# A change to a kernel

A Trainium2 kernel in raw Bass. Each change is traced through the code before it is run; then its result is given, and at the end why.

## The inputs

From the reference program:

~~~python
kernel_name = 'mk_gnn_ffn_d4_gnn_r8_32a928'
~~~

The reference program's inputs, by name, type and shape:

~~~text
x: float32 [256, 768]
src: int32 [4096]
dst: int32 [4096]
edge_type_3: int32 [4096]
L0_gnn_query_embs: float32 [8, 64, 768]
L0_gnn_W_rel1: float32 [3, 768, 768]
L0_gnn_W_root1: float32 [768, 768]
L0_gnn_b1: float32 [768]
L0_gnn_W_rel2: float32 [3, 768, 768]
L0_gnn_W_root2: float32 [768, 768]
L0_gnn_b2: float32 [768]
L0_gnn_Wg: float32 [768, 1536]
L0_gnn_bg: float32 [768]
L0_gnn_Wq: float32 [768, 1536]
L0_gnn_bq: float32 [768]
L0_ffn_g1: float32 [768]
L0_ffn_b1: float32 [768]
L0_ffn_g2: float32 [768]
L0_ffn_b2: float32 [768]
L0_ffn_Wr: float32 [768]
L0_ffn_br: float32 []
L0_ffn_Wq: float32 [768, 768]
L0_ffn_bq: float32 [768]
L0_ffn_Wk: float32 [768, 768]
L0_ffn_bk: float32 [768]
L0_ffn_Wv: float32 [768, 768]
L0_ffn_bv: float32 [768]
L0_ffn_Wo: float32 [768, 768]
L0_ffn_bo: float32 [768]
L0_ffn_Wm: float32 [768, 768]
L0_ffn_bm: float32 [768]
L0_ffn_W1: float32 [768, 384]
L0_ffn_bf1: float32 [384]
L0_ffn_W2: float32 [384, 768]
L0_ffn_bf2: float32 [768]
L1_gnn_W1: float32 [768, 1024]
L1_gnn_a_src1: float32 [4, 256]
L1_gnn_a_dst1: float32 [4, 256]
L1_gnn_b1: float32 [1024]
L1_gnn_g1: float32 [1024]
L1_gnn_be1: float32 [1024]
L1_gnn_Wr1: float32 [768, 1024]
L1_gnn_br1: float32 [1024]
L1_gnn_W2: float32 [1024, 768]
L1_gnn_a_src2: float32 [1, 768]
L1_gnn_a_dst2: float32 [1, 768]
L1_gnn_b2: float32 [768]
L1_gnn_g2: float32 [768]
L1_gnn_be2: float32 [768]
L1_gnn_Wr2: float32 [1024, 768]
L1_gnn_br2: float32 [768]
L1_ffn_Wr: float32 [8, 768]
L1_ffn_Wi: float32 [8, 384, 768]
L1_ffn_bi: float32 [8, 384]
L1_ffn_Wo: float32 [8, 768, 384]
L1_ffn_bo: float32 [8, 768]
L2_gnn_W1: float32 [1024, 768]
L2_gnn_att_src1: float32 [8, 128]
L2_gnn_att_dst1: float32 [8, 128]
L2_gnn_b1: float32 [1024]
L2_gnn_W2: float32 [768, 1024]
L2_gnn_att_src2: float32 [1, 768]
L2_gnn_att_dst2: float32 [1, 768]
L2_gnn_b2: float32 [768]
L2_ffn_gate_w: float32 [8, 768]
L2_ffn_gate_b: float32 [8]
L2_ffn_W1: float32 [8, 768, 768]
L2_ffn_B1: float32 [8, 768]
L2_ffn_W3: float32 [8, 768, 768]
L2_ffn_B3: float32 [8, 768]
L2_ffn_W2: float32 [8, 384, 768]
L2_ffn_B2: float32 [8, 768]
L2_ffn_Ws1: float32 [768, 768]
L2_ffn_Bs1: float32 [768]
L2_ffn_Ws3: float32 [768, 768]
L2_ffn_Bs3: float32 [768]
L2_ffn_Ws2: float32 [384, 768]
L2_ffn_Bs2: float32 [768]
L3_gnn_W: float32 [64, 64]
L3_gnn_attn_l: float32 [1, 12, 64]
L3_gnn_attn_r: float32 [1, 12, 64]
L3_gnn_W_res: float32 [64, 64]
L3_ffn_W_qkv: float32 [2304, 768]
L3_ffn_b_qkv: float32 [2304]
L3_ffn_W_gate: float32 [8, 768]
L3_ffn_b_gate: float32 [8]
L3_ffn_A: float32 [8, 16, 768]
L3_ffn_B_lora: float32 [8, 2304, 16]
L3_ffn_W_proj: float32 [768, 768]
L3_ffn_b_proj: float32 [768]
~~~

## The kernel

This version passes the check below. Parts that the changes do not touch are left out, as marked.

~~~python
from contextlib import ExitStack
import concourse.bass as bass
from concourse import mybir
P = 128
F32 = mybir.dt.float32
BF16 = mybir.dt.bfloat16
FR = mybir.dt.float32r
I32 = mybir.dt.int32
I16 = mybir.dt.int16
ALU = mybir.AluOpType
ACT = mybir.ActivationFunctionType
AX = mybir.AxisListType
N = 256
D = 768
KT = 6
NRAW = 6
TILE = 768
UNIT = 3 * TILE
NPAIR = 4
NROW = 3
BIG = -1.0e30
# ... lines 22 to 42 left out
class Queue:
    def __init__(self, sem):
        self.sem, self.count, self.items = sem, 0, []
    def do(self, fn, *after):
        self.count += 1
        self.items.append((after, fn, self.sem, 1))
        return (self.sem, self.count)
    def quiet(self, fn, *after):
        self.items.append((after, fn, None, 0))
    def dma(self, fn, sem, *after):
        self.items.append((after, fn, sem, 16))
    def emit(self, eng):
        seen = {}
        for after, fn, sem, inc in self.items:
# ... lines 57 to 61 left out
            if sem is not None:
                ins.then_inc(sem, inc)
class Bank:
    def __init__(self, t):
        self.t, self.free = t, ()
class Slot:
    def __init__(self, ap, sem):
        self.ap, self.sem, self.loads, self.free = ap, sem, 0, ()
def build(nc, dr, out, dbg=None):
    ctx = ExitStack()
    with ctx:
        def sb(name, n, dt=F32):
            return ctx.enter_context(nc.sbuf_tensor(name, [P, n], dt))
# ... lines 75 to 78 left out
        ring = [Slot(sb(f"w{i}", UNIT), newsem(f"s_w{i}")) for i in range(NRAW)]
        WH, WL = sb("WH", NPAIR * TILE, FR), sb("WL", NPAIR * TILE, FR)
        rows = [Slot(sb(f"r{i}", 1024), newsem(f"s_r{i}")) for i in range(NROW)]
        X = sb("X", 1536)
        XN = sb("XN", 1536)
        XTt = sb("XT", 1536)
        cp = sb("cp", NCOL)
        Cn = sb("Cn", 512)
        NM = sb("NM", 512)
        C1 = sb("C1", 512)
        NM1 = sb("NM1", 512)
        AhTt = sb("AhT", 1536)
# ... lines 91 to 96 stand in the diff
        s_x, s_c, s_e, s_q, s_f, s_out, s_dbg = (newsem(n) for n in (
            "s_x", "s_c", "s_e", "s_q", "s_f", "s_out", "s_dbg"))
        V, S, G, T, L = Queue(s_v), Queue(s_s), Queue(s_g), Queue(s_t), Queue(None)
        L2 = S
        x3 = X[:, :].rearrange("p (m f) -> p m f", m=2)
        xn3 = XN[:, :].rearrange("p (m f) -> p m f", m=2)
        XT = XTt[:, :].rearrange("p (k n) -> p k n", k=KT)
        AhT = AhTt[:, :].rearrange("p (r k n) -> p r k n", r=3, k=2)
        Cn3, NM3, C13, NM13 = (t[:, :].rearrange("p (m s) -> p m s", m=2) for t in (Cn, NM, C1, NM1))
        def col(name, i=0, n=None):
            a, w = COLS[name]
            return cp[:, a + i:a + i + (w - i if n is None else n)]
        ident = col("ident")
        sm_at = [0]
        def small(n):
            a = sm_at[0]
            sm_at[0] += n
            assert sm_at[0] <= 2560, sm_at[0]
            return SM[:, a:a + n]
        def wk(_at, **kw):
            n = 1
            for v in kw.values():
                n *= v
            names = list(kw)
            v = WK[:, _at:_at + n]
            if len(names) == 1:
                return v
            return v.rearrange("p (%s) -> p %s" % (" ".join(names), " ".join(names)),
                               **{k: kw[k] for k in names[:-1]})
        turn = [0, 0]
        def load(name, index, unit):
            s = ring[turn[0] % NRAW]
            turn[0] += 1
            src = dr[name] if index is None else dr[name][index]
            w = min(UNIT, src.shape[1] - unit * UNIT)
            src = src[:, unit * UNIT:unit * UNIT + w]
            L.dma(lambda e, s=s, src=src, w=w: e.dma_start(s.ap[:, 0:w], src), s.sem, *s.free)
            s.loads += 1
            s.tok = (s.sem, 16 * s.loads)
# ... lines 136 to 140 left out
        class Stream:
            def __init__(self, names, split=True, after=(), low=None):
                self.todo, self.tiles, self.at, self.split, self.after = [], [], 0, split, tuple(after)
                self.unit, self.low = None, low or V
                npair[0] += npair[0] % 2
                for name, index in names:
                    n = dr[name].shape[-1] // TILE
                    self.todo += [(name, index, j, n) for j in range(n)]
            def make(self):
                name, index, j, n = self.todo[len(self.tiles)]
                if j % 3 == 0:
                    self.unit = load(name, index, j // 3)
                u, o = self.unit, (j % 3) * TILE
                t = Tile()
                t.unit, t.last, t.raw, t.tok = u, j % 3 == 2 or j == n - 1, u.ap[:, o:o + TILE], u.tok
                if self.split:
                    i = npair[0] % NPAIR
                    npair[0] += 1
                    t.pair = i
                    h, l = WH[:, i * TILE:(i + 1) * TILE], WL[:, i * TILE:(i + 1) * TILE]
                    a = S.do(lambda e: e.activation(h, t.raw, ACT.Copy), u.tok, *pairs_free[i], *self.after)
                    a = self.low.do(lambda e: e.tensor_tensor(l, t.raw, h, ALU.subtract), a)
                    t.h, t.l, t.tok = h, l, a
                    if t.last:
                        u.free = (a,)
                self.tiles.append(t)
            def get(self, n=1):
                if self.split:
                    while len(self.tiles) < min(len(self.todo), self.at + NPAIR):
                        self.make()
                else:
                    while len(self.tiles) < self.at + n:
                        self.make()
                r = self.tiles[self.at:self.at + n]
                self.at += n
                return r
            def prime(self):
                if self.split:
                    while len(self.tiles) < min(len(self.todo), NPAIR - 1):
                        self.make()
            def done(self, tiles, tok):
                for t in tiles:
                    if self.split:
                        pairs_free[t.pair] = (tok,)
                    elif t.last:
                        t.unit.free = (tok,)
        def parts(w_is_left, wh, wl, x):
            if wl is None:
                return [(wh, x)] if w_is_left else [(x, wh)]
            xh, xl = x
            if w_is_left:
                return [(wh, xh), (wh, xl), (wl, xh)]
            return [(xh, wh), (xh, wl), (xl, wh)]
        def gemm_T(st, nf, kt, xs, after, evac):
            toks = []
            for f in range(nf):
                (t,) = st.get()
                b = bank()
                n = 256
                pr_ = []
                for k in range(kt):
                    if st.split:
                        pr_ += parts(True, t.h[:, k * P:(k + 1) * P], t.l[:, k * P:(k + 1) * P], xs(k))
                        n = xs(k)[0].shape[-1]
                    else:
                        pr_ += parts(True, t.raw[:, k * P:(k + 1) * P], None, xs(k))
                        n = xs(k).shape[-1]
                tk = mm(b, b.t[:, 0:n], pr_, [t.tok, *after])
                st.done([t], tk)
                r = evac(f, b.t[:, 0:n], tk)
                b.free = (r,)
                toks.append(r)
            return toks, tk
        def gemm_N(st, kt, xs, after, evac, nn=768, extra=None, more=None):
# ... lines 215 to 217 left out
            for c in range(0, nn, step):
# ... lines 219 to 221 left out
                for m in range(2):
# ... lines 223 to 226 left out
                    pr_ = []
                    for k in range(kt):
# ... lines 229 to 232 left out
                        ms = slice(m * P, (m + 1) * P)
                        i = tl[0].pair
                        wh = view(WH[:, i * TILE:(i + len(tl)) * TILE])
                        wl = view(WL[:, i * TILE:(i + len(tl)) * TILE])
# ... lines 237 to 241 left out
                    if h + w == 512 or last:
                        c0 = c - h
# ... lines 244 to 248 left out
        def load_row(name, width, parts=None):
            s = rows[turn[1] % NROW]
            turn[1] += 1
            if parts is None:
                L.dma(lambda e, s=s: e.dma_start(s.ap[:, 0:width], dr[name].partition_broadcast(P)), s.sem, *s.free)
            else:
                L.dma(lambda e, s=s: e.dma_start(s.ap[0:parts, 0:width], dr[name]), s.sem, *s.free)
            s.loads += 1
            s.tok = (s.sem, 16 * s.loads)
            return s
        bt = [0]
        def bank():
            b = banks[bt[0] % 8]
            bt[0] += 1
            return b
        def mm(b, o, pairs, after, first=True, last=True):
            n = len(pairs)
            tok = None
            for i, pr_ in enumerate(pairs):
                l, r = pr_[0], pr_[1]
                a = tuple(after) + tuple(b.free) if i == 0 else ()
                a += tuple(pr_[2:])
                fn = lambda e, l=l, r=r, st=(i == 0 and first), sp=(i == n - 1 and last): e.matmul(
                    o, l, r, start=st, stop=sp, skip_group_check=not (first and last))
                if i == n - 1:
                    tok = T.do(fn, *a)
                else:
                    T.quiet(fn, *a)
            return tok
# ... lines 278 to 281 left out
        def copy(o, i, *after):
            ev[0] += 1
            if ev[0] % 2:
                return S.do(lambda e: e.activation(o, i, ACT.Copy), *after)
            return V.do(lambda e: e.tensor_copy(o, i), *after)
        def act(o, i, f, *after, bias=0.0, scale=1.0, accum=None):
            kw = dict(bias=bias, scale=scale)
            if accum is not None:
                kw["accum_out"] = accum
            return S.do(lambda e: e.activation(o, i, f, **kw), *after)
        def tt(o, a, b, op, *after, q=None):
            return (q or V).do(lambda e: e.tensor_tensor(o, a, b, op), *after)
        def ts(o, a, s1, s2, op0, op1, *after, q=None):
            if op1 is None:
                return (q or V).do(lambda e: e.tensor_scalar(o, a, s1, None, op0), *after)
            return (q or V).do(lambda e: e.tensor_scalar(o, a, s1, s2, op0, op1), *after)
        def stt(o, a, s, b, op0, op1, *after):
            return V.do(lambda e: e.scalar_tensor_tensor(out=o, in0=a, scalar=s, in1=b, op0=op0, op1=op1), *after)
        def red(o, a, op, *after, negate=None):
# ... lines 301 to 307 stand in the diff
            sts = [small(12), small(12)]
            for m in range(2):
                for c in range(2):
                    t = V.do(lambda e, m=m, c=c: e.bn_stats(
                        sts[m][:, 6 * c:6 * c + 6], src[:, m, c * half:(c + 1) * half]), *per_tile(after, m))
# ... lines 313 to 321 stand in the diff
            bs = [bank() for _ in range(kt // 2)]
            for m in range(2):
                for k in range(kt):
                    b, h = bs[k // 2], (k % 2) * 256
                    t = tr(b, b.t[:, h + m * P:h + (m + 1) * P], src[:, m, k * P:(k + 1) * P], per_tile(after, m))
                    if m and k % 2:
                        b.tok = t
            toks = []
            for k in range(0, kt, 2):
                b = bs[k // 2]
                if evac2 is not None:
                    r = evac2(k, b.t[:, :].rearrange("p (k n) -> p k n", k=2), b.tok)
                    b.free = (r,)
                    toks.append(r)
                elif evac is not None:
                    r = [evac(k + h, b.t[:, h * 256:h * 256 + 256], b.tok) for h in range(2)]
                    b.free = tuple(r)
                    toks += r
                else:
                    t = copy(dst[:, k:k + 2, :], b.t[:, :].rearrange("p (k n) -> p k n", k=2), b.tok, *dst_free)
                    b.free = (t,)
                    toks += [t, t]
            return toks
        def lin_node(lhs, after, w, wtok, n, evac, extra=None):
            toks, t = [], None
            for m in range(2):
                for c0 in range(0, n, 512):
                    c1 = min(n, c0 + 512)
                    b = bank()
                    o = b.t[:, 0:c1 - c0]
                    pairs = [(l[:, m * P:(m + 1) * P], r[:, c0:c1]) for l, r in zip(lhs, w)]
                    if extra is not None:
                        pairs.append(extra(m, c0, c1))
                    t = mm(b, o, pairs, tuple(after) + tuple(wtok))
                    r = evac(m, c0, c1, o, t)
                    b.free = (r,)
                    toks.append(r)
            return toks, t
        def lin_T(w, f, rhs, after, n=256):
            b = bank()
            o = b.t[:, 0:n]
# ... lines 363 to 368 stand in the diff
        def to_split(k, p, t, *after):
            return split(XSv[:, 0, k, :], XSv[:, 1, k, :], p, t, *after)
        def xs_split(k):
            return XSv[:, 0, k, :], XSv[:, 1, k, :]
        def pair(lt, *more):
            return ([lt[0], *more], [lt[1], *more])
        def tiles(v, k):
            return [v[:, i, :] for i in range(k)]
        MARKS.append(("adj", len(T.items)))
        ei = wk(16640, a=96).bitcast(I32)
        L.dma(lambda e: e.dma_start(ei, dr["edges"]), s_e)
        L.dma(lambda e: e.dma_start(x3, dr["x"].rearrange("(m p) f -> p m f", p=P)), s_x)
        L.dma(lambda e: e.dma_start(cp[:, :], dr["cols"]), s_c)
        ctok = (s_c, 16)
        qT = wk(0, k=6, n=512)
        L.dma(lambda e: e.dma_start(wk(0, n=3072), dr["queries"]), s_q)
        lt = ln(x3, xn3, D, [(s_x, 16), ctok])
        xtt = to_T(xn3, KT, XT, pair(lt, ctok))
        qh, ql = (v[:, :].rearrange("p (k n) -> p k n", k=6) for v in (AS, XS))
        sq = Stream([("Wgq", None)], after=[(s_q, 16)], low=G)
# ... lines 389 to 401 left out
        for c in range(NEDGE_T):
# ... lines 403 to 405 left out
            for j in range(6):
                fn = lambda e, j=j, u=u, c=c: e.matmul(
# ... lines 408 to 442 left out
        nmt = ts(NM[:, :], Cn[:, :], 0.0, BIG, ALU.is_equal, ALU.mult, ctot)
# ... lines 444 to 446 left out
        c1t = ts(NM1[:, :], C1[:, :], 0.0, BIG, ALU.is_equal, ALU.mult, t)
# ... lines 448 to 651 left out
        xt = to_nodes(r, lambda c, p, t: tt(x3[:, :, c], x3[:, :, c], p, ALU.add, t))
        ndbg = [0]
        dbg_after = []
        def snapshot(toks):
            if dbg is None:
                return []
            i = ndbg[0]
            ndbg[0] += 1
            L.dma(lambda e: e.dma_start(dbg[i].rearrange("(m p) f -> p m f", p=P), x3), s_dbg, *toks)
            return [(s_dbg, 16 * ndbg[0])]
        xt = list(xt) + snapshot(xt)
# ... lines 663 to 720 left out
        st = Stream([("f0Wq", None), ("f0Wk", None), ("f0Wv", None)], after=xt)
        st.prime()
        lt = ln(x3, xn3, D, xt)
# ... lines 724 to 727 left out
            def f(k, p, t):
                t = act(nT[:, k, :], p, ACT.Identity, t, bias=col(be, k, 1), scale=col(g, k, 1))
                nt.append(t)
                split(XSv[:, 0, k, :], XSv[:, 1, k, :], nT[:, k, :], t)
                return t
            return f
        nt = []
        to_T(HN, KT, nT, pair(lt2), evac=affine_split("f0g1", "f0b1"))
        ns = (V.sem, V.count)
# ... lines 737 to 740 left out
        zb.free = (srt,)
        qA, kA = wk(3072, k=6, n=256), wk(4608, k=6, n=256)
        vA = wk(6144, m=2, f=768)
        qk, _ = gemm_T(st, 6, 6, xs_split, [ns], lambda f, p, t: act(
            qA[:, f, :], p, ACT.Identity, t, bias=col("f0bq", f, 1)))
# ... lines 746 to 750 left out
        b.free = (t,)
# ... lines 752 to 765 left out
        a, _ = gemm_T(st, 6, 6, xs_split, [ns], lambda f, p, t: act(
            kA[:, f, :], p, ACT.Identity, t, bias=col("f0bk", f, 1)))
# ... lines 768 to 775 left out
        b.free = (mrt,)
# ... lines 777 to 781 left out
        b.free = (mtt,)
        rb = load_row("f0bv", 768)
        vt, vlast = gemm_N(st, 6, xs_split, [ns],
                           lambda m, c0, c1, p, t: tt(vA[:, m, c0:c1], p, rb.ap[:, c0:c1], ALU.add, t, rb.tok))
        rb.free = tuple(vt)
# ... lines 787 to 811 left out
        st = Stream([("f0Wom", None), ("f0W12", None)])
        rb = load_row("f0bom", 768, parts=2)
        hx = wk(0, m=2, f=768)
        toks = []
        ob = {}
        for c in range(0, 768, 256):
# ... lines 818 to 821 left out
            for part in range(2):
                if part:
                    to = st.get(2)
                src = (lambda k: xs_split(k)) if part == 0 else (lambda k: (GSv[:, 0, k, :], GSv[:, 1, k, :]))
                i = to[0].pair
                wh = WH[:, i * TILE:(i + 2) * TILE].rearrange("p (t k c) -> p t k c", t=2, k=6)
                wl = WL[:, i * TILE:(i + 2) * TILE].rearrange("p (t k c) -> p t k c", t=2, k=6)
                for m in range(2):
                    b = ob[m]
                    pr_ = []
                    for k in range(6):
                        x = src(k)
                        ms = slice(m * P, (m + 1) * P)
# ... lines 835 to 839 left out
                    for q, pp in enumerate(pr_):
                        fn = lambda e, pp=pp, o=o, a=(part == 0 and q == 0), z=(part == 1 and q == n - 1): e.matmul(
                            o, pp[0], pp[1], start=a, stop=z, skip_group_check=True)
                        aft = [*pp[2:]]
# ... lines 844 to 849 left out
                    if part and (h + 256 == 512 or c == 512):
                        c0 = c - h
# ... lines 852 to 855 left out
        rb.free = (t,)
        ot = toks
        lt = ln(hx, xn3, D, ot)
        nt = []
        to_T(xn3, KT, nT, pair(lt, t), evac=affine_split("f0g2", "f0b2"))
        ns = (V.sem, V.count)
        gtmp = wk(3072, k=3, n=256)
        GH = [GS[:, 1536 * i:1536 * (i + 1)].rearrange("p (a k n) -> p a k n", a=2, k=3) for i in range(2)]
        def gelu_split(i, bias, *free):
            def f(k, p, t):
                t = act(gtmp[:, k, :], p, ACT.Gelu, t, bias=bias(k))
                return split(GH[i][:, 0, k, :], GH[i][:, 1, k, :], gtmp[:, k, :], t, *free)
            return f
        gt, _ = gemm_T(st, 3, 6, xs_split, [ns], gelu_split(0, lambda k: col("f0bf1", k, 1)))
        rb = load_row("f0bf2", 768)
        t = tt(x3, x3, hx, ALU.add, *ot)
        t = tt(x3, x3, rb.ap[:, 0:768].unsqueeze(1).broadcast_to((P, 2, 768)), ALU.add, t, rb.tok)
        rb.free = (t,)
        xt, t = gemm_N(st, 3, lambda k: (GH[0][:, 0, k, :], GH[0][:, 1, k, :]), gt, lambda m, c0, c1, p, tk, t=t: tt(
            x3[:, m, c0:c1], x3[:, m, c0:c1], p, ALU.add, tk, t))
# ... lines 876 to 893 stand in the diff
                    t = tt(t4, x4, r4, ALU.mult, *after, row.tok, *([t] if t else []))
                    t = red(a[:, m, :], t4, ALU.add, t)
# ... lines 896 to 904 stand in the diff
            mx = small(2 * H).rearrange("p (m h) -> p m h", m=2)
            for h0 in range(0, H, 2):
                h1 = min(H, h0 + 2)
                b = bank()
                for h in range(h0, h1):
                    for k in range(2):
                        t = tr(b, b.t[:, (h - h0) * 256 + k * P:(h - h0) * 256 + (k + 1) * P],
                               asr[:, k, h:h + 1].broadcast_to((P, P)), (ast, adt))
                for h in range(h0, h1):
                    for m in range(2):
                        r = ttr(E[:, m, h, :], b.t[:, (h - h0) * 256:(h - h0 + 1) * 256], NMm[:, m, :], ALU.add,
                                ALU.max, 3.0 * BIG, mx[:, m, h:h + 1], t, *cmt)
                b.free = (r,)
            if during is not None:
                during()
            b1, b2, den = (small(2 * H).rearrange("p (m h) -> p m h", m=2) for _ in range(3))
            t = tt(mx, mx, ads, ALU.add, r)
            t = stt(mx, mx, 0.2, mx, ALU.mult, ALU.max, t)
            t2 = stt(b2, ads, 0.2, mx, ALU.mult, ALU.subtract, t)
# ... lines 924 to 927 left out
            toks = []
# ... lines 929 to 948 left out
            def agg(h):
# ... lines 950 to 955 left out
                for m in range(2):
                    for c0 in range(0, C, 512):
                        c1 = min(C, c0 + 512)
# ... lines 959 to 964 left out
                        if j == per - 1 or h == H - 1:
                            q = o_evac(m, h - j, h + 1, c0, c1, b.t[:, 0:j * C + c1 - c0], den[:, m, :], (t, dt))
                            b.free = (q,)
                            toks.append(q)
                pfree[h % 3] = (t,)
            for h in range(H + 2):
                if h < H:
                    soft(h)
                if 1 <= h < H + 1:
                    turn_p(h - 1)
                if h >= 2:
                    agg(h - 2)
            return toks, t
        def scale_evac(dst, C):
            def f(m, h0, h1, c0, c1, p, den, toks):
                if c1 - c0 < C:
                    return V.do(lambda e: e.tensor_scalar(dst[:, m, c0:c1], p, den[:, h0:h0 + 1], None, ALU.mult),
                                *toks)
                n = h1 - h0
                return tt(dst[:, m, h0 * C:h1 * C].rearrange("p (h c) -> p h c", h=n),
# ... lines 985 to 1013 stand in the diff
                o += [ups[i], downs[i - 1]]
            return o + [downs[n - 1]]
        def to_XS(lt, keep=False):
            def evac2(k, p, t):
                if keep:
                    r = copy(XT[:, k:k + 2, :], p, t)
                    split(XSv[:, 0, k:k + 2, :], XSv[:, 1, k:k + 2, :], XT[:, k:k + 2, :], r)
                    return r
                return split(XSv[:, 0, k:k + 2, :], XSv[:, 1, k:k + 2, :], p, t)
            r = to_T(xn3, KT, XT, pair(lt), evac2=evac2)
            return [*r, (V.sem, V.count)]
        MARKS.append(("L1gnn", len(T.items)))
# ... lines 1026 to 1078 stand in the diff
            q = small(2 * n * n).rearrange("p (m e j) -> p m e j", m=2, e=n)
            sel = small(2 * n).rearrange("p (m e) -> p m e", m=2)
            for m in range(2):
                vj = val[:, m, :].unsqueeze(1).broadcast_to((P, n, n))
                ve = val[:, m, :].unsqueeze(2).broadcast_to((P, n, n))
                a = tt(q[:, m, :, :], vj, ve, ALU.is_equal, t)
                a = tt(q[:, m, :, :], q[:, m, :, :], lt8[:, 0:n, 0:n], ALU.mult, a)
                b = tt(g[:, m, :, :], vj, ve, ALU.is_gt, t)
                b = tt(g[:, m, :, :], g[:, m, :, :], q[:, m, :, :], ALU.add, a, b)
                b = red(sel[:, m, :], g[:, m, :, :], ALU.add, b)
            return sel, ts(sel, sel, 2.0, None, ALU.is_lt, None, b)
        def gate_logits(wname, xT, xtt):
            b = bank()
            wvw = col(wname).rearrange("p (k e) -> p k e", k=6)
            for m in range(2):
                t = mm(b, b.t[:, 8 * m:8 * m + 8],
                       [(xT[:, k, m * P:(m + 1) * P], wvw[:, k, :]) for k in range(6)], xtt)
# ... lines 1096 to 1115 left out
        st = Stream(ups_downs(8, [("f1Wi", e) for e in range(8)], [("f1Wo", e) for e in range(8)]), after=xt)
        st.prime()
        lt = ln(x3, xn3, D, xt)
        xtt = to_XS(lt, keep=True)
# ... lines 1120 to 1122 left out
        b.free = (t,)
# ... lines 1124 to 1128 left out
        xt = [None] * 4
        def biases(comb, n, row):
            cT, cTt = comb_T(comb, n, cbt, 0)
            rb = load_row(row, 768, parts=n)
# ... lines 1133 to 1141 left out
        def down(gt, comb, e, gi):
            idx = [0]
            def evac(m, c0, c1, p, t):
                i = 2 * m + (1 if c0 else 0)
                xv = x3[:, m, c0:c1]
                xt[i] = stt(xv, p, comb[:, m, e:e + 1], xv, ALU.mult, ALU.add, t, xt[i], cbt) if comb is not None \
                    else tt(xv, xv, p, ALU.add, t, xt[i])
                return xt[i]
            G_ = GH[gi]
            _, t = gemm_N(st, 3, lambda k: (G_[:, 0, k, :], G_[:, 1, k, :]), gt, evac)
            gfree[gi] = (t,)
        for e in range(8):
            gt, _ = gemm_T(st, 3, 6, xs_split, xtt, gelu_split(e % 2, lambda k, e=e: col("f1bi", e * 3 + k, 1),
# ... lines 1155 to 1157 left out
            if pend:
                down(*pend.pop())
            pend.append((gt, comb, e, e % 2))
        down(*pend.pop())
        xt0 = list(xt) + snapshot(xt)
        MARKS.append(("L2gnn", len(T.items)))
        st = Stream([("g2W1", None)], after=xt0)
        st.prime()
        lt = ln(x3, xn3, D, xt0)
# ... lines 1167 to 1190 stand in the diff
            tl += [("f2Ws1", None), ("f2Ws3", None)] if e == 8 else [("f2W1", e)]
            if e:
                tl.append(("f2W2", e - 1))
            if e < 8:
                tl.append(("f2W3", e))
            else:
                tl[-3:] = [("f2Ws1", None), ("f2W2", 7), ("f2Ws3", None)]
        st = Stream(tl + [("f2Ws2", None)], after=xt0)
        st.prime()
        lt = ln(x3, xn3, D, xt0)
        xtt = to_XS(lt, keep=True)
        b, z, t = gate_logits("f2gw", XT, xtt)
        sc = small(16).rearrange("p (m e) -> p m e", m=2)
        t = V.do(lambda e, z=z: e.tensor_copy(sc, z), t)
        b.free = (t,)
        sm, t = softmax8(sc, t)
        t = norm8(sc, sc, sm, t)
        sg = small(16).rearrange("p (m e) -> p m e", m=2)
        t = tt(sg, sc, col("f2gb").unsqueeze(1).broadcast_to((P, 2, 8)), ALU.add, t)
        gs = small(8).rearrange("p (m g) -> p m g", m=2)
        t = red(gs, sg.rearrange("p m (g a) -> p m g a", a=2), ALU.add, t)
        keep, t = top2(gs, 4, t)
# ... lines 1213 to 1226 left out
        for e in range(9):
# ... lines 1228 to 1230 left out
            H = hb[i]
            r1, _ = gemm_T(st, 6, 6, xs_split, xtt, lambda f, p, t: act(
# ... lines 1233 to 1235 left out
            r3, _ = gemm_T(st, 6, 6, xs_split, [], lambda f, p, t: stt(
# ... lines 1237 to 1250 left out
        xt = list(xt) + snapshot(xt)
# ... lines 1252 to 1256 left out
        lt = ln(x3, xn3, D, xt)
        xtt = to_T(xn3, KT, XT, pair(lt))
# ... lines 1259 to 1263 left out
        for m in range(2):
            for k in range(6):
                if k % 2 == 0:
                    b = bank()
                h = (k % 2) * 256
                t = mm(b, b.t[:, h:h + 256], [(XT[:, k, m * P:(m + 1) * P], BD)], [*xtt, ctok])
                if k % 2:
                    pv = b.t[:, :].rearrange("p (k a n) -> p k a n", k=2, a=2)
                    c0 = (k - 1) * P
                    fo = ft[:, m, c0:c0 + 256].rearrange("p (k n) -> p k n", k=2)
                    ro = res[:, m, c0:c0 + 256].rearrange("p (k n) -> p k n", k=2)
                    t1 = act(fo, pv[:, :, 0, :], ACT.Copy, t, *xt[:4])
                    t2 = V.do(lambda e, ro=ro, pv=pv: e.tensor_copy(ro, pv[:, :, 1, :]), t, t1, *xt[:4])
                    b.free = (t1, t2)
                    ftt.append(t1)
                    rtt.append(t2)
        rs, rd = load_row("g3al", 768), load_row("g3ar", 768)
# ... lines 1281 to 1288 stand in the diff
        st.prime()
        lt = ln(x3, xn3, D, xt)
        xtt = to_XS(lt, keep=True)
        b, z, t = gate_logits("f3gw", XT, xtt)
        pr = small(16).rearrange("p (m e) -> p m e", m=2)
        t = tt(pr, z, col("f3gb").unsqueeze(1).broadcast_to((P, 2, 8)), ALU.add, t)
        b.free = (t,)
        sm, t = softmax8(pr, t)
        t = norm8(pr, pr, sm, t)
        sel, t = top2(pr, 8, t)
        t = tt(pr, pr, sel, ALU.mult, t)
        t = ts(pr, pr, 2.0, None, ALU.mult, None, t)
        A6 = [LA[:, k * P:(k + 1) * P] for k in range(6)]
        ad = wk(0, m=2, f=128)
        adt = []
        for m in range(2):
            b = bank()
            t2 = mm(b, b.t[:, 0:P], [(XT[:, k, m * P:(m + 1) * P], A6[k]) for k in range(6)], [*xtt, ltok])
# ... lines 1307 to 1314 left out
        bs = [bank() for _ in range(3)]
        for f in range(6):
            (w,) = st.get()
            b, h = bs[f // 2], (f % 2) * 256
            pr_ = [x for k in range(6) for x in parts(True, w.h[:, k * P:(k + 1) * P], w.l[:, k * P:(k + 1) * P],
                                                      xs_split(k))]
            for q, pp in enumerate(pr_):
                fn = lambda e, pp=pp, b=b, h=h, a=(q == 0 and f % 2 == 0): e.matmul(
# ... lines 1323 to 1334 left out
        b.free = (adTt,)
# ... lines 1336 to 1346 left out
        for f in range(6):
            (w,) = st.get()
            b = bank()
            pr_ = [x for k in range(6) for x in parts(True, w.h[:, k * P:(k + 1) * P], w.l[:, k * P:(k + 1) * P],
# ... lines 1351 to 1356 left out
        rb = load_row("f3bv", 768)
# ... lines 1358 to 1360 left out
        rb.free = tuple(vt)
        ctt = attention(qA, kA, vA, [*qk, *vt], 5120, lambda k, p, t: to_split(k, p, t, vlast))
        rb = load_row("f3bp", 768)
        t = tt(x3, x3, bcast2(rb, 768), ALU.add, rb.tok, *lt)
        xt, t = gemm_N(st, 6, xs_split, ctt, lambda m, c0, c1, p, tk, t=t: tt(
# ... lines 1366 to 1368 left out
        L.quiet(lambda e: e.wait_ge(s_out, 16))
        if dbg is not None:
            L.quiet(lambda e: e.wait_ge(s_dbg, 16 * ndbg[0]))
# ... lines 1372 to 1374 left out
        def _(e):
            L.emit(e)
        @block.scalar
        def _(e):
            S.emit(e)
        @block.vector
        def _(e):
            V.emit(e)
        @block.gpsimd
        def _(e):
            G.emit(e)
        @block.tensor
        def _(e):
            T.emit(e)
def _lay(i):
    import numpy as np
    def W(w):
        k, n = w.shape
        return w.reshape(k // P, P, n).transpose(1, 0, 2).reshape(P, -1)
    def T6(w):
        k, n = w.shape
        return w.reshape(k // P, P, n // P, P).transpose(1, 2, 0, 3).reshape(P, -1)
    def T3(w):
# ... lines 1398 to 1404 stand in the diff
    def C(v):
        return np.asarray(v).reshape(-1, P).T
    def wide(v):
        v = np.asarray(v).reshape(-1)
        return np.broadcast_to(v, (P, v.size))
    a = {}
    i = {k: np.asarray(v) for k, v in i.items()}
    a["x"] = i["x"]
    a["edges"] = np.concatenate([i[k].reshape(P, NEDGE_T) for k in ("src", "dst", "edge_type_3")], 1)
    a["queries"] = W(i["L0_gnn_query_embs"].reshape(512, D).T)
    for n in ("1", "2"):
        a["Wrel" + n] = np.stack([T6(w) for w in i["L0_gnn_W_rel" + n]])
# ... lines 1417 to 1422 left out
    a["f0W12"] = np.concatenate([T6(i["L0_ffn_W1"]), T3(i["L0_ffn_W2"])], 1)
# ... lines 1424 to 1479 left out
def kernel(**inputs):
# ... lines 1481 to 1484 left out
    dr = {k: nc.dram_tensor(k + "_in", v.shape, mybir.dt.from_np(v.dtype), kind="ExternalInput").ap()
# ... lines 1486 to 1491 left out
~~~

## The check

Each version is built for the chip and then run in the instruction-level simulator with its race detector on. The run must end, and the outputs must be finite and agree with the reference within bounds. A version can fail by a data race, a semaphore race, a deadlock, NaN or inf, wrong values, a read of memory that it has not written, or a refusal by the build. The simulator fills memory that was never written with NaN and refuses most reads of bytes that still belong to an earlier tile.

## Change 1, to the kernel above

~~~diff
--- before.py
+++ after.py
@@ -91,6 +91,8 @@
         SM = sb("SM", 2560)
         with nc.sbuf_tensor("pad", [P, 8192], F32), nc.sbuf_tensor("AS", [P, 3072], FR) as AS, \
                 nc.sbuf_tensor("XS", [P, 3072], FR) as XS, nc.sbuf_tensor("GS", [P, 3072], FR) as GS:
+            pass
+        with nc.sbuf_tensor("pad8", [P, 13312], F32), nc.sbuf_tensor("HS", [P, 4096], FR) as HS:
             pass
         WK = sb("WK", 17408)
         s_v, s_s, s_g, s_t = newsem("s_v"), newsem("s_s"), newsem("s_g"), newsem("s_t")
@@ -301,7 +303,17 @@
             if negate:
                 return V.do(lambda e: e.tensor_reduce(o, a, AX.X, op, negate=True), *after)
             return V.do(lambda e: e.tensor_reduce(o, a, AX.X, op), *after)
+        tiny = small(1)
+        tinyt = (V.do(lambda e: e.memset(tiny, 1.0)),)
+        def fetch(f):
+            act(small(1), tiny, f, *tinyt)
         def ln(src, dst, F, after, dst_free=()):
+            ag, rs, t = ln_stats(src, F, after)
+            return [V.do(lambda e, m=m: e.tensor_scalar(
+                dst[:, m, 0:F], src[:, m, 0:F], ag[:, m, 0:1], rs[:, m:m + 1], ALU.subtract, ALU.mult), t, *dst_free)
+                for m in range(2)]
+        def ln_stats(src, F, after):
+            fetch(ACT.Sqrt)
             half = F // 2
             ag = small(4).rearrange("p (m a) -> p m a", m=2)
             rs = small(2)
@@ -313,9 +325,7 @@
                 t = V.do(lambda e, m=m: e.bn_aggr(ag[:, m, :], sts[m]), t)
             t = act(rs, ag[:, :, 1], ACT.Sqrt, t, bias=col("eps"))
             t = V.do(lambda e: e.reciprocal(rs, rs), t)
-            return [V.do(lambda e, m=m: e.tensor_scalar(
-                dst[:, m, 0:F], src[:, m, 0:F], ag[:, m, 0:1], rs[:, m:m + 1], ALU.subtract, ALU.mult), t, *dst_free)
-                for m in range(2)]
+            return ag, rs, t
         def per_tile(after, m):
             return after[m] if isinstance(after, tuple) else after
         def to_T(src, kt, dst, after, evac=None, dst_free=(), evac2=None):
@@ -363,6 +373,7 @@
             t = mm(b, o, [(l[:, f * P:(f + 1) * P], r) for l, r in zip(w, rhs)], after)
             return b, o, t
         ASv, XSv, GSv = (v[:, :].rearrange("p (a k n) -> p a k n", a=2, k=6) for v in (AS, XS, GS))
+        HSv = HS[:, :].rearrange("p (a k n) -> p a k n", a=2, k=8)
         def split(h, l, src, *after, low=None):
             a = S.do(lambda e: e.activation(h, src, ACT.Copy), *after)
             return (low or V).do(lambda e: e.tensor_tensor(l, src, h, ALU.subtract), a)
@@ -876,18 +887,22 @@
         xt = list(xt) + snapshot(xt)
         def ttr(o, a, b, op0, op1, init, acc, *after):
             return V.do(lambda e: e.tensor_tensor_reduce(o, a, b, 1.0, init, op0, op1, acc), *after)
-        def head_dots(xl, H, C, row_s, row_d, after, tmp):
+        def head_dots(xl, H, C, row_s, row_d, after, tmp, ready):
             res = []
             t = None
+            if ready is not None:
+                ab = [small(2 * H).rearrange("p (m h) -> p m h", m=2) for _ in range(2)]
+                for h in range(H):
+                    for m in range(2):
+                        for a, row in zip(ab, (row_s, row_d)):
+                            i, n = (2 * h + m) * C % 3072, h * C
+                            t = ttr(tmp[:, i:i + C], xl[:, m, n:n + C], row.ap[:, n:n + C], ALU.mult, ALU.add, 0.0,
+                                    a[:, m, h:h + 1], *ready(m, h), row.tok, *after, *([t] if t else []))
+                row_s.free = row_d.free = (t,)
+                return [(a, t) for a in ab]
             for row in (row_s, row_d):
                 a = small(2 * H).rearrange("p (m h) -> p m h", m=2)
                 for m in range(2):
-                    if H <= 8:
-                        for h in range(H):
-                            t = ttr(tmp[:, h * C:(h + 1) * C], xl[:, m, h * C:(h + 1) * C],
-                                    row.ap[:, h * C:(h + 1) * C], ALU.mult, ALU.add, 0.0, a[:, m, h:h + 1],
-                                    *after, row.tok, *([t] if t else []))
-                        continue
                     x4 = xl[:, m, :].rearrange("p (h c) -> p h c", h=H)
                     r4 = row.ap[:, 0:H * C].rearrange("p (h c) -> p h c", h=H)
                     t4 = tmp[:, 0:H * C].rearrange("p (h c) -> p h c", h=H)
@@ -896,9 +911,10 @@
                 row.free = (t,)
                 res.append((a, t))
             return res
-        def gat(H, C, xl, xlt, row_s, row_d, Cm, NMm, cmt, E0, o_evac, free=(), during=None):
+        def gat(H, C, xl, xlt, row_s, row_d, Cm, NMm, cmt, E0, o_evac, free=(), during=None, ready=None):
             tmp = WK[:, E0:E0 + 3072]
-            (asr, ast), (ads, adt) = head_dots(xl, H, C, row_s, row_d, [*xlt, *free], tmp)
+            (asr, ast), (ads, adt) = head_dots(
+                xl, H, C, row_s, row_d, [*(() if ready else xlt), *free], tmp, ready)
             E = wk(E0, m=2, h=H, n=256)
             PT = [wk(E0 + 2 * H * 256 + 512 * i, k=2, n=256) for i in range(3)]
             F = [wk(E0 + 2 * H * 256 + 1536 + 512 * i, m=2, n=256) for i in range(3)]
@@ -985,29 +1001,49 @@
                           p.rearrange("p (h c) -> p h c", h=n),
                           den[:, h0:h1].unsqueeze(2).broadcast_to((P, n, C)), ALU.mult, *toks)
             return f
+        def scale_add(dst, src, C, *after):
+            def f(m, h0, h1, c0, c1, p, den, toks):
+                for h in range(h0, h1):
+                    a = h * C + c0
+                    o = (h - h0) * C
+                    t = stt(dst[:, m, a:a + c1 - c0], p[:, o:o + c1 - c0], den[:, h:h + 1], src(m, slice(a, a + c1 - c0)),
+                            ALU.mult, ALU.add, *toks, *after)
+                return t
+            return f
         def bcast2(row, n):
             return row.ap[:, 0:n].unsqueeze(1).broadcast_to((P, 2, n))
-        def lin8(name, src, after, evac):
+        def lin8(name, after, evac):
+            st = Stream([(name, None)])
             toks = []
             for u in range(3):
-                w = load8(name, u)
-                W = w.ap[:, 0:2048].rearrange("p (k c) -> p k c", k=8)
-                for m in range(2):
-                    b = bank()
-                    t = mm(b, b.t[:, 0:256], [(src[:, k, m * P:(m + 1) * P], W[:, k, :]) for k in range(8)],
-                           [*after, w.tok])
-                    r = evac(m, u * 256, (u + 1) * 256, b.t[:, 0:256], t)
-                    b.free = (r,)
-                    toks.append(r)
-                w.free = (t,)
+                bs = [bank(), bank()]
+                for k in range(8):
+                    j = (8 * u + k) % 3
+                    if j == 0:
+                        (w,) = st.get()
+                    aft = [w.tok] if j == 0 else []
+                    wh, wl = w.h[:, j * 256:(j + 1) * 256], w.l[:, j * 256:(j + 1) * 256]
+                    for m in range(2):
+                        ms = slice(m * P, (m + 1) * P)
+                        pr_ = parts(False, wh, wl, (HSv[:, 0, k, ms], HSv[:, 1, k, ms]))
+                        b = bs[m]
+                        for q, pp in enumerate(pr_):
+                            fn = lambda e, pp=pp, b=b, a=(k == 0 and q == 0), z=(k == 7 and q == 2): e.matmul(
+                                b.t[:, 0:256], pp[0], pp[1], start=a, stop=z)
+                            x = []
+                            if q == 0:
+                                x = aft + (list(b.free) if k == 0 else []) + (list(after[k]) if u == 0 else [])
+                            if q == 2 and (k == 7 or (m == 1 and j == 2)):
+                                t = T.do(fn, *x)
+                            else:
+                                T.quiet(fn, *x)
+                        if k == 7:
+                            r = evac(m, u * 256, (u + 1) * 256, b.t[:, 0:256], t)
+                            b.free = (r,)
+                            toks.append(r)
+                    if j == 2:
+                        st.done([w], t)
             return toks
-        def load8(name, u):
-            s = ring[turn[0] % NRAW]
-            turn[0] += 1
-            L.dma(lambda e: e.dma_start(s.ap[:, 0:2048], dr[name][u]), s.sem, *s.free)
-            s.loads += 1
-            s.tok = (s.sem, 16 * s.loads)
-            return s
         def ups_downs(n, ups, downs):
             o = [ups[0]]
             for i in range(1, n):
@@ -1026,53 +1062,63 @@
         st = Stream([("g1W1", None)], after=xt)
         st.prime()
         lt = ln(x3, xn3, D, xt)
-        xtt = to_XS(lt, keep=True)
+        xtt = to_XS(lt)
         xl = wk(0, m=2, f=1024)
         xlt, _ = gemm_N(st, 6, xs_split, xtt, lambda m, c0, c1, p, t: copy(xl[:, m, c0:c1], p, t), nn=1024)
         rT = wk(2048, k=8, n=256)
         rt = []
         def skip1():
-            a, _ = gemm_T(Stream([("g1Wr1", None)], split=False), 8, 6, lambda k: XT[:, k, :], xtt,
+            a, _ = gemm_T(Stream([("g1Wr1", None)]), 8, 6, xs_split, xtt,
                           lambda f, p, t: act(rT[:, f, :], p, ACT.Identity, t, bias=col("g1br1", f, 1)))
             rt.extend(a)
-        rs, rd = load_row("g1as1", 1024), load_row("g1ad1", 1024)
+        rs, rd, rb = load_row("g1as1", 1024), load_row("g1ad1", 1024), load_row("g1b1", 1024)
         o1 = wk(4096, m=2, f=1024)
-        ot, t = gat(4, 256, xl, xlt, rs, rd, C13, NM13, [c1t], 6144, scale_evac(o1, 256),
-                    during=skip1)
-        rb = load_row("g1b1", 1024)
-        t = tt(o1, o1, bcast2(rb, 1024), ALU.add, *ot, rb.tok)
-        rb.free = (t,)
-        lt = ln(o1, o1, 1024, [t])
+        ot, t = gat(4, 256, xl, xlt, rs, rd, C13, NM13, [c1t], 6144,
+                    scale_add(o1, lambda m, c: rb.ap[:, c], 256, rb.tok), during=skip1,
+                    ready=lambda m, h: [xlt[2 * (h // 2) + m]])
+        rb.free = tuple(ot)
+        lt = ln(o1, o1, 1024, ot)
         h1T = wk(0, k=8, n=256)
-        nt = to_T(o1, 8, h1T, lt, evac=lambda k, p, t: act(
-            h1T[:, k, :], p, ACT.Relu, t, *ot, bias=col("g1be1", k, 1), scale=col("g1g1", k, 1)))
-        h1t = tt(h1T, h1T, rT, ALU.add, *nt, *rt)
+        h1t = []
+        def hidden1(k, p, t):
+            for i in range(2):
+                t = act(h1T[:, k + i, :], p[:, i, :], ACT.Relu, t, *ot, bias=col("g1be1", k + i, 1),
+                        scale=col("g1g1", k + i, 1))
+            a = tt(h1T[:, k:k + 2, :], h1T[:, k:k + 2, :], rT[:, k:k + 2, :], ALU.add, t, *rt)
+            a = split(HSv[:, 0, k:k + 2, :], HSv[:, 1, k:k + 2, :], h1T[:, k:k + 2, :], a, *rt)
+            h1t.extend([[a], [a]])
+            return t
+        to_T(o1, 8, None, lt, evac2=hidden1)
         xl = wk(2048, m=2, f=768)
-        xlt = lin8("g1W2", h1T, [h1t], lambda m, c0, c1, p, t: copy(xl[:, m, c0:c1], p, t))
+        xlt = lin8("g1W2", h1t, lambda m, c0, c1, p, t: copy(xl[:, m, c0:c1], p, t))
         r2 = []
         def skip2():
-            rb = load_row("g1br2", 768)
-            r2t = lin8("g1Wr2", h1T, [h1t], lambda m, c0, c1, p, t: tt(
-                x3[:, m, c0:c1], x3[:, m, c0:c1], p, ALU.add, t, *lt))
-            r2t = tt(x3, x3, bcast2(rb, 768), ALU.add, *r2t, rb.tok)
-            rb.free = (r2t,)
-            r2.append(r2t)
+            rb, rc = load_row("g1br2", 768), load_row("g1be2", 768)
+            t = tt(x3, x3, bcast2(rb, 768), ALU.add, rb.tok, *lt)
+            t = tt(x3, x3, bcast2(rc, 768), ALU.add, rc.tok, t)
+            rb.free = rc.free = (t,)
+            r2.extend(lin8("g1Wr2", h1t, lambda m, c0, c1, p, a: tt(
+                x3[:, m, c0:c1], x3[:, m, c0:c1], p, ALU.add, t, a)))
         rs, rd = load_row("g1as2", 768), load_row("g1ad2", 768)
         o1 = wk(3584, m=2, f=768)
-        ot, t = gat(1, 768, xl, xlt, rs, rd, C13, NM13, [c1t], 6144, scale_evac(o1, 768),
-                    during=skip2)
-        rb = load_row("g1b2", 768)
-        t = tt(o1, o1, bcast2(rb, 768), ALU.add, *ot, rb.tok)
-        rb.free = (t,)
-        lt = ln(o1, o1, 768, [t])
-        rb = load_row("g1g2", 768)
-        t = tt(o1, o1, bcast2(rb, 768), ALU.mult, *lt, rb.tok)
-        rb.free = (t,)
-        rb = load_row("g1be2", 768)
-        t = tt(o1, o1, bcast2(rb, 768), ALU.add, t, rb.tok)
-        rb.free = (t,)
-        t = tt(x3, x3, o1, ALU.add, t, *r2)
-        xt = [t] + snapshot([t])
+        held = {}
+        def late(m, c):
+            return held["b"].ap[:, c]
+        def skip2_and_rows():
+            skip2()
+            held["b"], held["g"] = load_row("g1b2", 768), load_row("g1g2", 768)
+        def last_evac(m, h0, h1, c0, c1, p, den, toks):
+            return scale_add(o1, late, 768, held["b"].tok)(m, h0, h1, c0, c1, p, den, toks)
+        ot, t = gat(1, 768, xl, xlt, rs, rd, C13, NM13, [c1t], 6144, last_evac, during=skip2_and_rows)
+        held["b"].free = tuple(ot)
+        rg = held["g"]
+        ag, rr, t = ln_stats(o1, 768, ot)
+        xt = []
+        for m in range(2):
+            a = stt(o1[:, m, :], o1[:, m, :], ag[:, m, 0:1], rg.ap[:, 0:768], ALU.subtract, ALU.mult, t, rg.tok)
+            xt.append(stt(x3[:, m, :], o1[:, m, :], rr[:, m:m + 1], x3[:, m, :], ALU.mult, ALU.add, a, *r2))
+        rg.free = tuple(xt)
+        xt = xt + snapshot(xt)
         lt8 = col("lt8").rearrange("p (e j) -> p e j", e=8)
         def top2(val, n, t):
             g = small(2 * n * n).rearrange("p (m e j) -> p m e j", m=2, e=n)
@@ -1167,24 +1213,27 @@
         xtt = to_XS(lt)
         xl = wk(0, m=2, f=1024)
         xlt, _ = gemm_N(st, 6, xs_split, xtt, lambda m, c0, c1, p, t: copy(xl[:, m, c0:c1], p, t, *xt0[:4]), nn=1024)
-        rs, rd = load_row("g2as1", 1024), load_row("g2ad1", 1024)
+        rs, rd, rb = load_row("g2as1", 1024), load_row("g2ad1", 1024), load_row("g2b1", 1024)
         o1 = wk(2048, m=2, f=1024)
-        ot, t = gat(8, 128, xl, xlt, rs, rd, Cn3, NM3, [nmt], 6144, scale_evac(o1, 128))
-        rb = load_row("g2b1", 1024)
-        t = tt(o1, o1, bcast2(rb, 1024), ALU.add, *ot, rb.tok)
-        rb.free = (t,)
-        h1T = wk(4096, k=8, n=256)
-        nt = to_T(o1, 8, h1T, [t], evac=lambda k, p, t: act(h1T[:, k, :], p, ACT.Relu, t))
+        ot, t = gat(8, 128, xl, xlt, rs, rd, Cn3, NM3, [nmt], 6144,
+                    scale_add(o1, lambda m, c: rb.ap[:, c], 128, rb.tok),
+                    ready=lambda m, h: [xlt[2 * (h // 4) + m]])
+        rb.free = tuple(ot)
+        h1t = []
+        def hidden2(k, p, t):
+            a = act(HSv[:, 0, k:k + 2, :], p, ACT.Relu, t)
+            a = stt(HSv[:, 1, k:k + 2, :], p, 0.0, HSv[:, 0, k:k + 2, :], ALU.max, ALU.subtract, a)
+            h1t.extend([[a], [a]])
+            return a
+        to_T(o1, 8, None, ot, evac2=hidden2)
         xl = wk(0, m=2, f=768)
-        xlt = lin8("g2W2", h1T, nt, lambda m, c0, c1, p, t: copy(xl[:, m, c0:c1], p, t, *ot))
-        rs, rd = load_row("g2as2", 768), load_row("g2ad2", 768)
-        o1 = wk(2048, m=2, f=768)
-        ot, t = gat(1, 768, xl, xlt, rs, rd, Cn3, NM3, [nmt], 6144, scale_evac(o1, 768))
-        rb = load_row("g2b2", 768)
-        t = tt(o1, o1, bcast2(rb, 768), ALU.add, *ot, rb.tok)
-        rb.free = (t,)
-        t = tt(x3, x3, o1, ALU.add, t)
-        xt0 = [t] + snapshot([t])
+        xlt = lin8("g2W2", h1t, lambda m, c0, c1, p, t: copy(xl[:, m, c0:c1], p, t, *ot))
+        rs, rd, rb = load_row("g2as2", 768), load_row("g2ad2", 768), load_row("g2b2", 768)
+        tx = tt(x3, x3, bcast2(rb, 768), ALU.add, rb.tok, *lt)
+        rb.free = (tx,)
+        xt0, t = gat(1, 768, xl, xlt, rs, rd, Cn3, NM3, [nmt], 6144,
+                     scale_add(x3, lambda m, c: x3[:, m, c], 768, tx))
+        xt0 = list(xt0) + snapshot(xt0)
         MARKS.append(("L2ffn", len(T.items)))
         tl = []
         for e in range(9):
@@ -1281,8 +1330,7 @@
         o1 = wk(3072, m=2, f=768)
         ot, t = gat(12, 64, ft, ftt, rs, rd, Cn3, NM3, [nmt], 4608, scale_evac(o1, 64))
         t = tt(o1, o1, res, ALU.add, *ot, *rtt)
-        t = ts(o1, o1, 0.0, None, ALU.max, None, t)
-        t = tt(x3, x3, o1, ALU.add, t)
+        t = stt(x3, o1, 0.0, x3, ALU.max, ALU.add, t)
         xt = [t] + snapshot([t])
         MARKS.append(("L3ffn", len(T.items)))
         st = Stream([("f3Wqkv", 0), ("f3Wqkv", 1), ("f3Wqkv", 2), ("f3Wp", None)], after=xt)
@@ -1398,7 +1446,7 @@
         k, n = w.shape
         return w.reshape(k // P, P, n // 256, 256).transpose(1, 2, 0, 3).reshape(P, -1)
     def T8(w):
-        return np.stack([W(w[:, c * 256:(c + 1) * 256]) for c in range(3)])
+        return w.reshape(8, P, 3, 256).transpose(1, 2, 0, 3).reshape(P, -1)
     def two(a, b, n):
         a, b = (v.reshape(P, -1, n * TILE) for v in (a, b))
         return np.stack([a, b], 2).reshape(P, -1)
~~~

### Trace

1. The diff, in order.
 - SBUF overlay: `pad8` (13312) and `HS` (4096, FR), freed before `WK`.
 - `tiny`/`fetch`; `ln` cut into `ln_stats` plus a final scale.
 - `HSv` view, k=8.
 - `head_dots`/`gat`: new `ready` path, and the `H <= 8` branch removed.
 - `scale_add`; `lin8` rebuilt on `Stream` pairs; `load8` dropped.
 - L1gnn: XT no longer kept, `skip1` split, `hidden1`, row loads moved, LN affine folded.
 - L2gnn: `hidden2`, output added into `x3` directly.
 - L3gnn: a fused `stt`.
 - `T8`: a 2-D layout.

2. Overlay. 8192+3·3072 = 17408, so AS, XS and GS are WK columns 8192, 11264 and 14336 onward. 13312+4096 = 17408, so HS is 13312..17408. Peak space is unchanged. HS covers all of GS and XS's last 1024 columns (XS low part, k=2..5). The overlaps need checking in steps 6 and 8.

3. `fetch`. V's memset of `tiny` comes first; S waits `tinyt`, then writes a fresh `small(1)` that nobody reads. Each `ln` adds one column to the 2560. The total depends on lines left out and cannot be formed; growth is about a dozen columns. `ln_stats` returns the reciprocal's token, and the final scale still waits on it.

4. `head_dots` with `ready`. For H=4, C=256, `i = (2h+m)*256` runs 0, 256, ... 1792. For H=8, C=128 it ends at 1920. Both stay within 2048 columns of `tmp`, with no wrap. Does `xlt[2*(h//2)+m]` name the right block? `gemm_N` loops c outside m and evacuates when `h + w == 512`, so tokens come as (block 0, m0), (block 0, m1), (block 1, m0), (block 1, m1). Heads 0 and 1 at C=256 fill block 0; at C=128, `h//4` does the same. Does dropping `xlt` from `after` expose the aggregation's read of `xl` by T? The last `ttr` chains on all earlier ones, which waited on all four `xlt` tokens. T's transposes wait `(ast, adt)`, both that last token, so T is ordered behind every copy.
 For H=1 and no `ready`, the tt/red path runs: t4 is (P,1,768), the reduce output (P,1), and `xlt` is still in `after`. Legal.

5. `lin8` and `T8`. `reshape(8,P,3,256).transpose(1,2,0,3)` gives columns in order u, k, c: 6144 in all, 8 tiles of 768, units 2304, 2304 and 1536. Chunk 8u+k sits in tile (8u+k)//3 at j=(8u+k)%3.
 - First trip, u=0: k=0 gets tile 0. At k=2, m=1, q=2, `T.do` gives t and `st.done([w], t)`. k=3 gets tile 1, whose lookahead makes tile 4 on tile 0's pair, whose free token is already set.
 - Middle, u=0 to 1: k=6 gets tile 2, k=7 has j=1, so both m use `T.do` for evacuation. At u=1, k=0, j=2, m=1 issues `T.do` and tile 2 is released.
 - Last: 23%3=2, so tile 7 is released with m=1's token.
 Could bank m=1 read weights early? `aft` is used for both m, and T is in order. `after[k]` is waited for only when u=0; later u are behind it on T. The two groups use different banks, with `start` once per bank, so neither `first_mm` clear hits the other: the Trainium skill states that the clear covers the one 2 KiB bank. The operands `xh`, `wh`, `wl`, `xl` are all FR.

6. `hidden1`. XS is now read by `skip1` in `during`. For H=4 the gat work area is E 6144..8192, PT ..9728, F ..11264, ending exactly where XS starts. Does writing HS over XS's low part overtake `skip1`'s matmuls? Both the V add and `split(..., a, *rt)` wait on `rt`, the S evacuations of all eight groups, each behind its last matmul. This is closed. `h1T` (0..2048) overwrites `xl`: `*ot` covers every aggregation evacuation. PSUM p is read by two S acts, the second waiting on the first; `b.free` is that second token. `h1t` gets two lists a call, four calls, so `after[0..7]` exist, each a V token behind the S write of the high half.

7. Rows, three slots. as1, ad1, b1 take s0, s1, s2, given in relative numbers. as2 and ad2 take s0 and s1, free from `head_dots`. In `during`, g1br2 takes s2 (free = `ot`), g1be2 s0 (free set by the second `head_dots`), g1b2 s1, g1g2 s2 (free set in `skip2`). `held["b"]` is filled before any evacuation calls `late`. `rb` and `rc` in `skip2` are locals; the outer `rb` lambda is evaluated inside `gat`, before `rb` is rebound. Every wait names a token created earlier in trace order, so no cycle can form through the in-order queues, and each DMA reload waits for readers of the previous load.

8. L1 end and L2. xl at 2048..3584 lies over `rT`; the copies follow matmuls that waited for all `h1t`, hence for the adds reading `rT`. The affine: (o1−mean)·g, then times rr plus x3, with be2 and br2 already in x3; `*r2` orders the skip sums. The arithmetic agrees with the removed form.
 In L2, H=8 gives E ..10240, PT ..11776, F ..13312, ending where HS begins. `hidden2` writes relu(p) on S, then V computes max(p,0)−h with a single PSUM operand; the bank frees on V's token. Old matmul readers of GS and XS are earlier on T than the transposes S waits for; the Trainium skill says matmuls complete in program order.

9. `scale_add`. For C=256, p is 512 wide, o=0 and 256, a=h·256; for C=768 the pieces are 512 and 256 with o=0. In L2 dst and src are the same x3 slice, behind `tx`, which waits on `lt`. `xt0` becomes four V tokens, a list as later uses need. `stt(x3, o1, 0.0, x3, max, add)` equals the three removed lines. The waits dropped with the separate bias adds are replaced by `rb.tok` in `after`.

10. `skip1` now splits `g1Wr1`; its tile per f keeps the same k·128 slicing through `t.h` and `t.l`. XT has no other visible reader in L1gnn before L1ffn refills it with `keep=True`.

11. Weighing: no printed line leaves a read unordered or a value altered. The riskiest access is HS over the tail of XS while `skip1` may be reading; `split(..., a, *rt)` closes it. What remains open is the SM assert and the left-out parts of `gemm_N` and `gat`. The forecast is a pass.

Verdict before the run: it passes the check (chance of passing: 83 in 100).

### Result

The version passed the check.

## Why change 1 passed

A near version failed with a data race:

~~~text
RaceCondition: Single-core race (core 0)
READ(SM) without proper synchronization with prior op WRITE(SM) which is Activation instruction #404, but this READ is only synchronized with Activation instructions through #403.
Prior Instruction I-1185 : ACT Activation out=[dt.float32@SM_set:[[2560, 128], [1, 1]]] in=[dt.float32@SM_set:[[2560, 128], [1, 1]], 0, 1, 0] func=ActivationFunctionType.Sqrt  update:S[s_s]++1
Current Instruction I-1188 : ACT Activation out=[dt.float32@SM_set:[[2560, 128], [1, 1]]] in=[dt.float32@SM_set:[[2560, 128], [1, 1]], 0, 1, 0] func=ActivationFunctionType.Sqrt  update:S[s_s]++1
~~~

From that version to this one:

~~~diff
--- before.py
+++ after.py
@@ -306,4 +306,6 @@
         tiny = small(1)
         tinyt = (V.do(lambda e: e.memset(tiny, 1.0)),)
+        def fetch(f):
+            act(small(1), tiny, f, *tinyt)
         def ln(src, dst, F, after, dst_free=()):
             ag, rs, t = ln_stats(src, F, after)
@@ -312,5 +314,5 @@
                 for m in range(2)]
         def ln_stats(src, F, after):
-            act(tiny, tiny, ACT.Sqrt, *tinyt)
+            fetch(ACT.Sqrt)
             half = F // 2
             ag = small(4).rearrange("p (m a) -> p m a", m=2)
~~~

The easiest place to break was the activation-table prefetch in `ln_stats`. `fetch` runs `act(small(1), tiny, f, *tinyt)`. Its input `tiny` has one writer, V's `memset`, which `tinyt` waits for, and its output is a fresh `SM` column that nothing reads. No Activation result is read or overwritten by a later prefetch, so no wait between prefetches is needed.

The near version ran `act(tiny, tiny, ACT.Sqrt, *tinyt)`. Every `ln` then read and rewrote one column, while the wait still named only the memset. The message shows this: Activation I-1188 reads `SM` written by Activation I-1185, instruction #404, yet is synchronized only through #403. Both are `Sqrt` with one-element operands and immediates, so they are likely two such prefetches. The real `Sqrt` in `ln_stats` has two columns and `bias=col("eps")`.

The deciding rule comes from the message: program order on the Activation queue does not order a read after an earlier write there; a wait or an explicit drain must. The Trainium skill agrees, reporting a ScalarE accumulator output read stale by the next operation without a semaphore. What the near version would do on a chip is not run; its prefetch result feeds no output.

The trace in hindsight. The forecast was right. Step 3 decided it: S waits `tinyt`, then writes "a fresh `small(1)` that nobody reads". Step 11 ranked HS over XS as riskiest; the near version's fault lay in `SM` instead, though the wait on `rt` does close the HS overlap.

Step 9 is false in "equals the three removed lines": two lines were removed, the `ts` with `ALU.max` and the `tt` into `x3`; the `tt` adding `res` stays. The arithmetic still agrees.

The other numbers recount correctly: overlay offsets, the 8 tiles of `lin8`, the row slots, and work areas ending at 11264 and 13312.

Step 4's block order and step 3's `SM` total rested partly on left-out lines. The pass settles the `SM` assert, and in the simulator leaves no race from that order.

To carry over. When an instruction is added only for a side effect and repeated, check whether its output is its own later input: an in-place scratch needs a wait that covers its last write, or an explicit drain, even on one engine, while a constant input and a fresh output nobody reads need only the wait for the constant.
